# A change to a kernel

A Trainium2 kernel in raw Bass. Each change is traced through the code before it is run; then its result is given, and at the end why.

## The inputs

From the reference program:

~~~python
kernel_name = 'mk_flamingo_gated_d4_seqx_r8_5ba76f'
~~~

The reference program's inputs, by name, type and shape:

~~~text
x: float32 [32, 128, 128]
ctx_1024: float32 [32, 128, 128]
mask_BxS2_ff1: float32 [32, 128]
mask_Bx1xS2_bf1: bool [32, 1, 128]
mask_1x1xSxS2_ff0: float32 [1, 1, 128, 128]
mask_BxS2_ik0: int32 [32, 128]
g_xattn: float32 [4]
g_ffn: float32 [4]
L0_xattn_Wq: float32 [128, 128]
L0_xattn_bq: float32 [128]
L0_xattn_Wk: float32 [128, 128]
L0_xattn_bk: float32 [128]
L0_xattn_Wv: float32 [128, 128]
L0_xattn_bv: float32 [128]
L0_xattn_Wo: float32 [128, 128]
L0_xattn_bo: float32 [128]
L0_ffn_Wg: float32 [8, 128]
L0_ffn_bg: float32 [8]
L0_ffn_bias: float32 [8]
L0_ffn_W1: float32 [8, 512, 128]
L0_ffn_b1: float32 [8, 512]
L0_ffn_W2: float32 [8, 128, 512]
L0_ffn_b2: float32 [8, 128]
L0_ffn_Ws1: float32 [512, 128]
L0_ffn_bs1: float32 [512]
L0_ffn_Ws2: float32 [128, 512]
L0_ffn_bs2: float32 [128]
L1_xattn_wq: float32 [128, 128]
L1_xattn_wk: float32 [128, 128]
L1_xattn_wv: float32 [128, 128]
L1_xattn_ln_gamma: float32 [128]
L1_xattn_ln_beta: float32 [128]
L1_xattn_dense_w: float32 [128, 128]
L1_xattn_dense_b: float32 [128]
L1_ffn_Wr: float32 [128, 8]
L1_ffn_br: float32 [8]
L1_ffn_W1: float32 [8, 128, 256]
L1_ffn_b1: float32 [8, 256]
L1_ffn_W2: float32 [8, 256, 128]
L1_ffn_b2: float32 [8, 128]
L2_xattn_Wq: float32 [128, 128]
L2_xattn_bq: float32 [128]
L2_xattn_Wk: float32 [128, 128]
L2_xattn_bk: float32 [128]
L2_xattn_Wv: float32 [128, 128]
L2_xattn_bv: float32 [128]
L2_xattn_Wo: float32 [128, 128]
L2_xattn_bo: float32 [128]
L2_ffn_router_w: float32 [8, 128]
L2_ffn_w1: float32 [8, 128, 512]
L2_ffn_b1: float32 [8, 512]
L2_ffn_w2: float32 [8, 512, 128]
L2_ffn_b2: float32 [8, 128]
L3_xattn_Wq: float32 [128, 128]
L3_xattn_bq: float32 [128]
L3_xattn_Wk: float32 [128, 128]
L3_xattn_bk: float32 [128]
L3_xattn_Wv: float32 [128, 128]
L3_xattn_bv: float32 [128]
L3_xattn_Wo: float32 [128, 128]
L3_xattn_bo: float32 [128]
L3_ffn_w1: float32 [128, 512]
L3_ffn_b1: float32 [512]
L3_ffn_w2: float32 [512, 128]
L3_ffn_b2: float32 [128]
~~~

## The kernel

This version passes the check below. Parts that the changes do not touch are left out, as marked.

~~~python
import numpy as np
import concourse.bass as bass
from concourse import mybir
from contextlib import ExitStack
F32 = mybir.dt.float32
I32 = mybir.dt.int32
U8 = mybir.dt.uint8
ALU = mybir.AluOpType
ACT = mybir.ActivationFunctionType
AX = mybir.AxisListType.X
P = 128
D = 128
NB = 32
HEADS = 16
HD = D // HEADS
GROUPS = 4
PER = HEADS // GROUPS
# ... lines 18 to 21 left out
EPS = 1e-5
EPS_LN1 = 1e-6
EPS_K = 1e-6
NEG = 1e9
class Batch:
    def __init__(self, i, c):
        self.i, self.c = i, c
        self.n = i * 2 + c if not isinstance(i, int) else 2 * i + c
        self.slot = c % 2
        self.turn = i + c // 2
    def shift(self, k):
        return Batch(self.i, self.c + k)
def wait(eng, sem, value):
    if isinstance(value, int) and value <= 0:
# ... lines 36 to 50 stand in the diff
    return t[:, bass.ds(n * w, w)]
def moments(nc, dve, chain, base, stats, mean, var, total, gap):
    s = stats.rearrange("p (n c) -> p n c", c=6)
    nc.vector.tensor_tensor(mean, s[:, :, 1], s[:, :, 4], ALU.add)
    nc.vector.tensor_tensor(gap, s[:, :, 1], s[:, :, 4], ALU.subtract)
    nc.vector.tensor_tensor(total, s[:, :, 2], s[:, :, 5], ALU.add).then_inc(chain, 1)
    dve.wait_ge(chain, base + 1)
    nc.vector.tensor_scalar(mean, mean, 0.5, None, ALU.mult)
    nc.vector.scalar_tensor_tensor(out=gap, in0=gap, scalar=0.25, in1=gap, op0=ALU.mult, op1=ALU.mult).then_inc(chain, 1)
    dve.wait_ge(chain, base + 2)
    nc.vector.scalar_tensor_tensor(out=var, in0=total, scalar=1.0 / D, in1=gap, op0=ALU.mult, op1=ALU.add).then_inc(chain, 1)
    dve.wait_ge(chain, base + 3)
def rebuild_norm_scale(nc, sem, core, eps):
    chain, ready, root = sem("chain"), sem("var_ready"), sem("root_ready")
    done = sem("rstd_ready")
    with nc.Block() as block:
        @block.vector
        def _(dve):
            moments(nc, dve, chain, 0, core.stats[:], core.mean[:], core.var[:], core.half_sum[:], core.half_gap[:])
            nc.vector.tensor_scalar(core.rstd[:], core.var[:], eps, None, ALU.add).then_inc(ready, 1)
            dve.wait_ge(root, 1)
            nc.vector.reciprocal(core.rstd[:], core.root[:]).then_inc(done, 1)
            dve.wait_ge(done, 1)
        @block.scalar
        def _(act):
            act.wait_ge(ready, 1)
            nc.scalar.activation(core.root[:], core.rstd[:], ACT.Sqrt).then_inc(root, 1)
def softmax_attention(nc, sem, core, w, masked, src):
    ctx_in = [sem("ctx_in0"), sem("ctx_in1")]
    xn_ready = sem("xn_ready")
    xnT_ready, xnT_out = sem("xnT_ready"), sem("xnT_out")
    proj = sem("proj")
    q_out, k_out, v_out = sem("q_out"), sem("k_out"), sem("v_out")
    k_plain, bias_ready = sem("k_plain"), sem("bias_ready")
    scores, biased, top, shifted, expd = sem("scores"), sem("biased"), sem("top"), sem("shifted"), sem("expd")
    turned, probs_out, mixed = sem("turned"), sem("probs_out"), sem("mixed")
    recip, normed = sem("recip"), sem("normed")
    oT_ready, oT_out, y_ready = sem("oT_ready"), sem("oT_out"), sem("y_ready")
# ... lines 89 to 94 stand in the diff
            def load(b):
                wait(sp, proj, b.n - 1)
                sp.dma_start(core.ctxT[b.slot][:], core.ctxT_dram[bass.ds(b.n, 1) if not isinstance(b.n, int) else slice(b.n, b.n + 1)]
                             .rearrange("o d t -> d (o t)")).then_inc(ctx_in[b.slot], 16)
            load(Batch(0, 0))
            load(Batch(0, 1))
            with sp.Fori(0, (NB - 2) // 2) as i:
                for u in (0, 1):
# ... lines 103 to 253 stand in the diff
    proj, chain, var_ready, root_ready = sem("proj"), sem("chain"), sem("var_ready"), sem("root_ready")
    kv_in, kv_ready, qT_ready, qT_out, kv_out = sem("kv_in"), sem("kv_ready"), sem("qT_ready"), sem("qT_out"), sem("kv_out")
    att_ready, att_out, attT_ready, attT_out, y_ready = sem("att_ready"), sem("att_out"), sem("attT_ready"), sem("attT_out"), sem("y_ready")
    S, T, A, O = core.bankS, core.bankT, core.bankA, core.bankO
    B4 = BLOCK
    where = [S[0][:, 0:512], S[0][:, 512:1024], S[1][:, 0:512]]
    L = core.lin
    STEPS = 25
    with nc.Block() as block:
        @block.sync
        def _(sp):
            with sp.Fori(0, NB // B4) as r:
                wait(sp, proj, r)
                sp.dma_start(L.ctxT[:].rearrange("d (b t) -> d b t", b=B4),
                             core.ctxT_dram[bass.ds(r * B4, B4)].rearrange("b d t -> d b t")).then_inc(ctx_in, 16)
        @block.vector
        def _(dve):
            with dve.Fori(0, NB // B4) as r:
# ... lines 272 to 280 left out
                ins.then_inc(xn_ready, 1)
                dve.wait_ge(proj, r + 1)
# ... lines 283 to 289 left out
                nc.vector.tensor_scalar(L.var[:, 0:12], L.var[:, 0:12], EPS_LN1, None, ALU.add).then_inc(var_ready, 1)
# ... lines 291 to 310 left out
                for j in range(B4):
                    src = (A if j < 2 else O)[:, (j % 2) * 256:(j % 2) * 256 + 129]
# ... lines 313 to 339 left out
                dve.wait_ge(y_ready, r + 1)
# ... lines 341 to 348 left out
                nc.vector.tensor_scalar(L.var[:, 0:B4], L.var[:, 0:B4], EPS_LN1, None, ALU.add).then_inc(var_ready, 1)
# ... lines 350 to 357 left out
                xt = core.x[:, bass.ds(r * (B4 * D), B4 * D)]
# ... lines 359 to 365 left out
        def _(act):
            with act.Fori(0, NB // B4) as r:
                act.wait_ge(xnT_ready, r + 1)
                nc.scalar.activation(L.xnT[:], A[:, 0:512], ACT.Copy).then_inc(xnT_out, 1)
                act.wait_ge(var_ready, r * 2 + 1)
                nc.scalar.activation(L.root[:, 0:12], L.var[:, 0:12], ACT.Sqrt).then_inc(root_ready, 1)
                act.wait_ge(qT_ready, r + 1)
                nc.scalar.activation(L.qT[:], S[1][:, 512:1024], ACT.Copy).then_inc(qT_out, 1)
                act.wait_ge(attT_ready, r + 1)
                nc.scalar.activation(L.attT[:], A[:, 0:512], ACT.Copy).then_inc(attT_out, 1)
                act.wait_ge(var_ready, r * 2 + 2)
                nc.scalar.activation(L.root[:, 0:B4], L.var[:, 0:B4], ACT.Sqrt).then_inc(root_ready, 1)
        @block.tensor
        def _(pe):
            with pe.Fori(0, NB // B4) as r:
                pe.wait_ge(xn_ready, r + 1)
                for j in range(B4):
                    last = nc.tensor.transpose(A[:, j * P:(j + 1) * P], L.xn[:, j * D:(j + 1) * D], core.ident[:])
                last.then_inc(xnT_ready, 1)
                pe.wait_ge(ctx_in, r * 16 + 16)
                pe.wait_ge(xnT_out, r + 1)
# ... lines 387 to 389 left out
                last.then_inc(proj, 1)
# ... lines 391 to 411 left out
                last.then_inc(y_ready, 1)
def norm_and_route(nc, sem, core, w):
    xn_ready, xnT_ready, xnT_out, logit_ready, logit_out = (sem("xn_ready"), sem("xnT_ready"), sem("xnT_out"), sem("logit_ready"), sem("logit_out"))
    T, A = core.bankT, [core.bankA, core.bankO]
    routed = w.router is not None
    per = 2 if routed else 1
    with nc.Block() as block:
        @block.vector
        def _(dve):
            with dve.Fori(0, NB // 2) as i:
                for u in (0, 1):
                    n = Batch(i, u)
                    wait(dve, xnT_ready, n.n - 1) if u else wait(dve, xnT_ready, n.i * 2)
                    nc.vector.tensor_scalar(core.xn[u][:], tile_of(core.x, n.n), tile_of(core.mean, n.n, 1),
                                            tile_of(core.rstd, n.n, 1), ALU.subtract, ALU.mult).then_inc(xn_ready, 1)
                if routed:
                    for u in (0, 1):
                        n = Batch(i, u)
                        dve.wait_ge(logit_ready, n.n + 1)
                        nc.vector.tensor_tensor(tile_of(core.logits, n.n, E), A[u][:, 0:E], w.router_bias[:], ALU.add).then_inc(logit_out, 1)
        @block.scalar
        def _(act):
            with act.Fori(0, NB // 2) as i:
                for u in (0, 1):
                    n = Batch(i, u)
                    act.wait_ge(xnT_ready, n.n + 1)
                    if routed:
                        act.wait_ge(logit_ready, i * 2)
                        nc.scalar.activation(core.xnTs[u][:], T[u][:, 0:P], ACT.Copy).then_inc(xnT_out, 1)
                    nc.scalar.activation(tile_of(core.xnT, n.n), T[u][:, 0:P], ACT.Copy).then_inc(xnT_out, 1)
        @block.tensor
        def _(pe):
            with pe.Fori(0, NB // 2) as i:
                for u in (0, 1):
                    n = Batch(i, u)
                    pe.wait_ge(xn_ready, n.n + 1)
                    pe.wait_ge(xnT_out, i * (2 * per))
                    nc.tensor.transpose(T[u][:, 0:P], core.xn[u][:], core.ident[:]).then_inc(xnT_ready, 1)
                if routed:
                    for u in (0, 1):
                        n = Batch(i, u)
                        pe.wait_ge(xnT_out, n.n * 2 + 1)
                        pe.wait_ge(logit_out, i * 2)
                        nc.tensor.matmul(A[u][:, 0:E], core.xnTs[u][:], w.router[:], start=True, stop=True).then_inc(logit_ready, 1)
def route(nc, sem, core, kind, gate):
# ... lines 457 to 462 left out
    with nc.Block() as block:
        @block.vector
        def _(dve):
# ... lines 466 to 485 left out
            else:
                link(nc.vector.tensor_reduce(out=R.top[:], in_=v3(core.logits), op=ALU.max, axis=AX))
                nc.vector.tensor_tensor(v3(R.left), v3(core.logits), row(R.top), ALU.subtract).then_inc(act_in, 1)
# ... lines 489 to 511 left out
        def _(act):
            if kind == "top2":
                nc.scalar.activation(R.prob[:], core.logits[:], ACT.Sigmoid).then_inc(act_out, 1)
            else:
                act.wait_ge(act_in, 1)
                nc.scalar.activation(R.prob[:], R.left[:], ACT.Exp).then_inc(act_out, 1)
        @block.tensor
        def _(pe):
            if kind == "capacity":
                pe.wait_ge(rank_in, 1)
                nc.tensor.matmul(core.bankT[0][:, 0:N], core.upper[:], R.one[:], start=True, stop=True)
                nc.tensor.matmul(core.bankT[1][:, 0:N], core.ones[:], R.one[:], start=True, stop=True).then_inc(rank_ready, 1)
def feed_forward(nc, sem, core, w):
    hidden, hidden_out, y_ready, y_read, added, stats_new = (
        sem("hidden"), sem("hidden_out"), sem("y_ready"), sem("y_read"), sem("added"), sem("stats_new"))
    C, X = w.chunks, w.experts
# ... lines 528 to 533 left out
    with nc.Block() as block:
        @block.tensor
        def _(pe):
            with pe.Fori(0, NBLK // 2) as i:
                for j in range(2 * X + 1):
                    e, half = j % X, j // X
                    for c in range(C):
                        if j < 2 * X:
# ... lines 542 to 546 left out
                            nc.tensor.matmul(H[k % 2][:, 0:W], w.w1[:, (e * C + c) * P:(e * C + c + 1) * P],
                                             core.xnT[:, bass.ds(i * (2 * W) + half * W, W)], start=True, stop=True).then_inc(hidden, 1)
                        if j >= 1:
                            t = j - 1
                            f = t % X
                            if c == 0:
                                pe.wait_ge(hidden_out, i * (2 * X * C) + (t + 1) * C)
                                if t >= 2:
                                    pe.wait_ge(y_read, i * (2 * X) + t - 1)
                                else:
                                    pe.wait_ge(y_read, i * (2 * X))
# ... lines 558 to 561 left out
                            if c == C - 1:
                                last.then_inc(y_ready, 1)
        @block.scalar
        def _(act):
            with act.Fori(0, NBLK // 2) as i:
                for j in steps():
                    e = j % X
                    if j >= 2:
                        act.wait_ge(y_ready, i * (2 * X) + j - 1)
                    else:
                        act.wait_ge(y_ready, i * (2 * X))
                    for c in range(C):
                        k = j * C + c
                        act.wait_ge(hidden, i * (2 * X * C) + k + 1)
                        nc.scalar.activation(core.hidden[j % 2][:, c * W:(c + 1) * W], H[k % 2][:, 0:W], w.act,
                                             bias=w.b1[:, e * C + c:e * C + c + 1]).then_inc(hidden_out, 1)
        @block.vector
        def _(dve):
            with dve.Fori(0, NBLK // 2) as i:
                for j in steps():
                    e, half = j % X, j // X
                    dve.wait_ge(y_ready, i * (2 * X) + j + 1)
# ... lines 584 to 590 left out
                    for q in range(BLOCK):
                        xt = tile_of(core.x, tiles[q])
                        last = nc.vector.scalar_tensor_tensor(out=xt, in0=Y[j % 2][:, q * D:(q + 1) * D], scalar=weight(q), in1=xt,
                                                              op0=ALU.mult, op1=ALU.add)
                    last.then_inc(y_read, 1)
                    dve.wait_ge(y_read, i * (2 * X) + j + 1)
                    for q in range(BLOCK):
                        xt = tile_of(core.x, tiles[q])
# ... lines 599 to 601 left out
                    if e == X - 1:
# ... lines 603 to 606 left out
                        last.then_inc(stats_new, 1)
            dve.wait_ge(stats_new, NBLK)
class Named:
    pass
def program(nc, a, out):
    ctx = ExitStack()
    with ctx:
        phase = [""]
        def sb(name, cols, dt=F32):
            return ctx.enter_context(nc.sbuf_tensor(name, [P, cols], dt))
        taken = []
        def sem(name):
            taken.append(nc.alloc_semaphore(name=f"{phase[0]}_{name}"))
            return taken[-1]
        def give_back():
            with nc.Block() as block:
                @block.sync
                def _(sp):
                    for s in taken:
                        sp.sem_clear(s)
# ... lines 627 to 629 left out
        core = Named()
        core.ctxT_dram = a["ctxT"]
        core.bankA = ctx.enter_context(nc.psum_tensor("bankA", [P, 512], F32))
        core.bankS = [ctx.enter_context(nc.psum_tensor(f"bankS{h}", [P, 1024], F32)) for h in range(2)]
        core.bankT = [ctx.enter_context(nc.psum_tensor(f"bankT{h}", [P, 512], F32)) for h in range(2)]
        core.bankO = ctx.enter_context(nc.psum_tensor("bankO", [P, 512], F32))
        core.x = sb("x", NB * D)
        core.xnT = sb("xnT", NB * P)
        core.key_on = sb("key_on", NB * P)
        core.key_neg = sb("key_neg", NB * P)
        core.stats, core.rstd, core.root = sb("stats", NB * 6), sb("rstd", NB), sb("root", NB)
        core.mean, core.var, core.half_sum, core.half_gap, core.pause = sb("mean", NB), sb("var", NB), sb("half_sum", NB), sb("half_gap", NB), sb("pause", 1)
        core.gate = sb("gate", 8)
        core.ident, core.ones, core.upper = sb("ident", P), sb("ones", P), sb("upper", P)
        core.head_of4, core.own_block, core.own_head = sb("head_of4", PER * P), sb("own_block", D), sb("own_head", HEADS)
        core.perm, core.even16 = sb("perm", P), sb("even16", 2)
# ... lines 646 to 654 stand in the diff
        core.probs = [big[:, s * HEADS * P:(s + 1) * HEADS * P] for s in range(2)]
        core.probsT = [big[:, 2 * HEADS * P + s * PER * P:2 * HEADS * P + (s + 1) * PER * P] for s in range(2)]
        core.hidden = core.probs
        L = core.lin = Named()
        L.xn, L.xnT, L.qkv, L.vx, L.kvm, L.qT = cut(big, (512, 512, 1536, 4 * 129, 4 * 144, 512))
        lin = sb("lin", 3 * 512 + 72 + 36 + 12 + 12 + 12 + 64 + 64)
        L.ctxT, L.attT, L.y, L.stat6, L.mean, L.total, L.gap, L.var, L.root, L.rs, L.z, L.zr = cut(
            lin, (512, 512, 512, 72, 12, 12, 12, 12, 12, 12, 64, 64))
        L.twice, L.turned, L.part, L.att = core.key_on[:, 0:1024], core.key_on[:, 1024:2048], core.key_on[:, 2048:2560], core.key_on[:, 2560:3072]
        core.logits, core.weight = sb("logits", NB * E), sb("weight", NB * E)
        R = core.route = Named()
        R.prob, R.one, R.two, R.mark, R.left = (sb("route_" + name, NB * E) for name in ("prob", "one", "two", "mark", "left"))
        R.top, R.best = sb("route_top", NB), sb("route_best", NB)
# ... lines 668 to 672 left out
        first, chain, own1 = sem("first"), sem("chain"), sem("own1")
# ... lines 674 to 686 left out
        w.gate = 1
        w.wq, w.wk, w.wv, w.wd = (weight_tile(f"w{k}1", D, a[f"w{k}1"]) for k in "qkvd")
        w.gamma, w.beta, w.bd = (weight_tile(n, D, a[n].partition_broadcast(P)) for n in ("gamma", "beta", "bd1"))
        w.em = weight_tile("em", NB, a["em"])
        src = weight_tile("src", P, a["src"])
# ... lines 692 to 700 left out
        loads.append((ffn[0].router_bias[:], a["bg0"].partition_broadcast(P)))
        loads.append((extra[:], a["bias0"].partition_broadcast(P)))
        loads.append((ffn[1].router_bias[:], a["br1"].partition_broadcast(P)))
        loads.append((core.gate[:, 0:4], a["g_xattn"].partition_broadcast(P)))
        loads.append((core.gate[:, 4:8], a["g_ffn"].partition_broadcast(P)))
        loads.append((core.x[:].rearrange("p (n d) -> p n d", d=D), a["x"].rearrange("n p d -> p n d")))
        with nc.Block() as block:
            @block.sync
            def _(sp):
                for dst, s in loads:
                    sp.dma_start(dst, s).then_inc(loaded, 16)
                sp.wait_ge(loaded, 16 * len(loads))
            @block.gpsimd
# ... lines 714 to 720 stand in the diff
                pool.memset(core.head_of4[:], 1.0)
                pool.memset(core.own_block[:], 1.0)
                pool.memset(core.own_head[:], 1.0)
                pool.iota(core.countdown[:], pattern=[[0, NB], [-1, E]], base=E, channel_multiplier=0,
                          allow_small_or_imprecise_dtypes=True).then_inc(const0, 1)
                pool.wait_ge(const0, 1)
                pool.affine_select(out=core.ident[:], in_=core.ident[:], compare_op=ALU.not_equal, fill=1.0, base=0,
                                   pattern=[[-1, P]], channel_multiplier=1).then_inc(const1, 1)
                pv = core.perm[:].rearrange("p (h a) -> p h a", h=HEADS)
                pool.affine_select(out=pv, in_=pv, compare_op=ALU.not_equal, fill=1.0, base=0,
                                   pattern=[[-1, HEADS], [-HEADS, P // HEADS]], channel_multiplier=1).then_inc(const1, 1)
                pool.affine_select(out=core.upper[:], in_=core.ones[:], compare_op=ALU.is_ge, fill=0.0, base=0,
                                   pattern=[[1, P]], channel_multiplier=-1).then_inc(const1, 1)
# ... lines 734 to 741 left out
            def _(dve):
                dve.wait_ge(const2, 2)
                hs = core.own_head[:].rearrange("p (g s) -> p s g", s=PER)
                nc.vector.tensor_reduce(out=core.top[:, 0:PER], in_=hs, op=ALU.max, axis=AX).then_inc(chain, 1)
                nc.vector.tensor_reduce(out=core.even16[:], in_=core.own_head[:].rearrange("p (q r s) -> p r q s", r=2, s=2), op=ALU.max,
                                        axis=mybir.AxisListType.XY).then_inc(chain, 1)
                dve.wait_ge(chain, 1)
                nc.vector.tensor_tensor(core.head_of4[:].rearrange("p (s k) -> p s k", k=P), core.head_of4[:].rearrange("p (s k) -> p s k", k=P),
                                        core.top[:, 0:PER].rearrange("p (s o) -> p s o", o=1).to_broadcast([P, PER, P]), ALU.mult).then_inc(chain, 1)
                dve.wait_ge(loaded, 16 * len(loads))
                nc.vector.tensor_tensor(ffn[0].router_bias[:], ffn[0].router_bias[:], extra[:], ALU.add).then_inc(chain, 1)
                nc.vector.memset(ffn[2].router_bias[:], 0.0).then_inc(chain, 1)
                for l in (0, 2, 3):
                    nc.vector.tensor_scalar(W[l].bq[:], W[l].bq[:], float(HD) ** -0.5, None, ALU.mult).then_inc(chain, 1)
                with dve.Fori(0, NB) as n:
                    nc.vector.bn_stats(tile_of(core.stats, n, 6), tile_of(core.x, n)).then_inc(first, 1)
                dve.wait_ge(first, NB)
                dve.wait_ge(chain, 8)
            @block.scalar
            def _(act):
                act.wait_ge(loaded, 16 * len(loads))
                nc.scalar.activation(core.gate[:], core.gate[:], ACT.Tanh).then_inc(gate_done, 1)
        def load_weights(l):
# ... lines 765 to 770 left out
            with nc.Block() as block:
                @block.sync
                def _(sp):
                    for dst, s in parts:
                        sp.dma_start(dst, s).then_inc(landed, 16)
                    sp.wait_ge(landed, 16 * len(parts))
        def load_mask(l):
# ... lines 778 to 780 left out
            with nc.Block() as block:
                @block.sync
                def _(sp):
                    sp.dma_start(raw, a[f"mask{l}"].partition_broadcast(P)).then_inc(landed, 16)
                @block.vector
                def _(dve):
                    dve.wait_ge(landed, 16)
                    nc.vector.tensor_scalar(core.key_on[:], raw, 0.0, None, ALU.not_equal).then_inc(on, 1)
                    dve.wait_ge(on, 1)
                    nc.vector.tensor_scalar(core.key_neg[:], core.key_on[:], -1.0, NEG, ALU.add, ALU.mult).then_inc(neg, 1)
                    dve.wait_ge(neg, 1)
        for l in range(4):
# ... lines 793 to 800 left out
            else:
# ... lines 802 to 804 left out
                softmax_attention(nc, sem, core, W[l], l >= 2, src if l == 3 else None)
# ... lines 806 to 817 left out
        with nc.Block() as block:
            @block.sync
            def _(sp):
                sp.dma_start(out.rearrange("n p d -> p n d"), core.x[:].rearrange("p (n d) -> p n d", d=D)).then_inc(stored, 16)
                sp.wait_ge(stored, 16)
# ... lines 823 to 825 left out
def linear_attention_setup(nc, sem, core):
    done = sem("ones_column")
    with nc.Block() as block:
        @block.vector
        def _(dve):
            nc.vector.memset(core.lin.vx[:], 1.0).then_inc(done, 1)
            dve.wait_ge(done, 1)
def laid_out(inputs):
# ... lines 834 to 849 left out
    def first(m):
# ... lines 851 to 854 left out
    def bias(m):
# ... lines 856 to 883 left out
~~~

## The check

Each version is built for the chip and then run in the instruction-level simulator with its race detector on. The run must end, and the outputs must be finite and agree with the reference within bounds. A version can fail by a data race, a semaphore race, a deadlock, NaN or inf, wrong values, a read of memory that it has not written, or a refusal by the build. The simulator fills memory that was never written with NaN and refuses most reads of bytes that still belong to an earlier tile.

## Change 1, to the kernel above

~~~diff
--- before.py
+++ after.py
@@ -36,15 +36,15 @@
         return
     eng.wait_ge(sem, value)
 def pipelined(eng, step):
-    step(Batch(0, -1), False, False, True)
-    step(Batch(0, 0), False, True, True)
-    step(Batch(0, 1), True, True, True)
-    step(Batch(0, 2), True, True, True)
-    with eng.Fori(0, (NB - 4) // 2) as i:
+    for c in range(-2, 4):
+        step(Batch(0, c))
+    with eng.Fori(0, (NB - 6) // 2) as i:
         for u in (0, 1):
-            step(Batch(i, 3 + u), True, True, True)
-    step(Batch(0, NB - 1), True, True, False)
-    step(Batch(0, NB), True, False, False)
+            step(Batch(i, 4 + u))
+    for c in range(NB - 2, NB + 2):
+        step(Batch(0, c))
+def exists(b):
+    return not isinstance(b.n, int) or 0 <= b.n < NB
 def tile_of(t, n, w=D):
     if isinstance(n, int):
         return t[:, n * w:(n + 1) * w]
@@ -89,6 +89,7 @@
     y_read, x_new, stats_new = sem("y_read"), sem("x_new"), sem("stats_new")
     A, S, T, O = core.bankA, core.bankS, core.bankT, core.bankO
     q_norm = float(HD) ** -0.5
+    heads8 = lambda a: a.rearrange("p (h k) -> p h k", k=P)
     with nc.Block() as block:
         @block.sync
         def _(sp):
@@ -103,151 +104,185 @@
                     load(Batch(i, 2 + u))
         @block.vector
         def _(dve):
-            def step(b, back, middle, front):
-                n, c = b.shift(1), b.shift(-1)
-                if front:
-                    wait(dve, xnT_ready, n.n - 1)
-                    nc.vector.tensor_scalar(core.xn[n.slot][:], tile_of(core.x, n.n), tile_of(core.mean, n.n, 1),
-                                            tile_of(core.rstd, n.n, 1), ALU.subtract, ALU.mult).then_inc(xn_ready, 1)
-                if middle and masked:
+            def norm_x(n):
+                wait(dve, xnT_ready, n.n - 1)
+                nc.vector.tensor_scalar(core.xn[n.slot][:], tile_of(core.x, n.n), tile_of(core.mean, n.n, 1),
+                                        tile_of(core.rstd, n.n, 1), ALU.subtract, ALU.mult).then_inc(xn_ready, 1)
+            def norm_o(n):
+                o = O[:, 0:HEADS * (HD + 1)].rearrange("p (h c) -> p h c", c=HD + 1)
+                wait(dve, mixed, n.n * 4 + 4)
+                nc.vector.reciprocal(core.recip[:], o[:, :, HD]).then_inc(recip, 1)
+                wait(dve, recip, n.n + 1)
+                wait(dve, oT_ready, n.n)
+                nc.vector.tensor_tensor(core.o[:].rearrange("p (h c) -> p h c", c=HD), o[:, :, 0:HD],
+                                        core.recip[:].rearrange("p (h o) -> p h o", o=1).to_broadcast([P, HEADS, HD]), ALU.mult).then_inc(normed, 1)
+            def keys_values(n):
+                wait(dve, proj, n.n + 1)
+                wait(dve, scores, n.n * 2 - 2)
+                kz = core.kz[n.slot][:].rearrange("p (s k) -> p s k", k=P)
+                ms = core.head_of4[:].rearrange("p (s k) -> p s k", k=P)
+                if masked:
+                    nc.vector.scalar_tensor_tensor(out=core.k[:], in0=T[0][:, 0:P], scalar=w.bk[:, 0:1],
+                                                   in1=tile_of(core.key_on, n.n), op0=ALU.add, op1=ALU.mult).then_inc(k_plain, 1)
+                    wait(dve, k_plain, n.n + 1)
+                    nc.vector.tensor_tensor(kz, core.k[:].rearrange("p (o k) -> p o k", o=1).to_broadcast([P, PER, P]),
+                                            ms, ALU.mult).then_inc(k_out, 1)
+                else:
+                    nc.vector.scalar_tensor_tensor(out=kz, in0=T[0][:, 0:P].rearrange("p (o k) -> p o k", o=1).to_broadcast([P, PER, P]),
+                                                   scalar=w.bk[:, 0:1], in1=ms, op0=ALU.add, op1=ALU.mult).then_inc(k_out, 1)
+                wait(dve, mixed, n.n * 4 - 4)
+                nc.vector.tensor_tensor(core.v[n.slot][:].rearrange("p (h c) -> p h c", c=HD + 1)[:, :, 0:HD],
+                                        T[0][:, P:2 * P].rearrange("p (h c) -> p h c", c=HD),
+                                        w.bv[:].rearrange("p (h c) -> p h c", c=HD), ALU.add).then_inc(v_out, 1)
+            def softmax(n, hf):
+                if hf == 0 and masked:
                     if src is None:
-                        nc.vector.tensor_copy(core.bias[:], tile_of(core.key_neg, b.n)).then_inc(bias_ready, 1)
+                        nc.vector.tensor_copy(core.bias[:], tile_of(core.key_neg, n.n)).then_inc(bias_ready, 1)
                     else:
-                        nc.vector.tensor_tensor(core.bias[:], tile_of(core.key_neg, b.n), src[:], ALU.add).then_inc(bias_ready, 1)
-                    wait(dve, bias_ready, b.n + 1)
-                if middle:
-                    for hf in range(2):
-                        wait(dve, scores, b.n * 2 + hf + 1)
-                        wait(dve, turned, b.n * 4 - 4)
-                        half = core.probs[b.slot][:, hf * 1024:(hf + 1) * 1024]
-                        source = S[hf][:]
-                        if masked:
-                            nc.vector.tensor_tensor(half.rearrange("p (h k) -> p h k", k=P), source.rearrange("p (h k) -> p h k", k=P),
-                                                    core.bias[:].rearrange("p (o k) -> p o k", o=1).to_broadcast([P, 8, P]), ALU.add).then_inc(biased, 1)
-                            wait(dve, biased, b.n * 2 + hf + 1)
-                            source = half
-                        m = core.top[:, hf * 8:hf * 8 + 8]
-                        nc.vector.tensor_reduce(out=m, in_=source.rearrange("p (h k) -> p h k", k=P), op=ALU.max,
-                                                axis=AX).then_inc(top, 1)
-                        wait(dve, top, b.n * 2 + hf + 1)
-                        nc.vector.tensor_tensor(half.rearrange("p (h k) -> p h k", k=P), source.rearrange("p (h k) -> p h k", k=P),
-                                                m.rearrange("p (h o) -> p h o", o=1).to_broadcast([P, 8, P]), ALU.subtract).then_inc(shifted, 1)
-                if back:
-                    o = O[:, 0:HEADS * (HD + 1)].rearrange("p (h c) -> p h c", c=HD + 1)
-                    wait(dve, mixed, c.n * 4 + 4)
-                    nc.vector.reciprocal(core.recip[:], o[:, :, HD]).then_inc(recip, 1)
-                    wait(dve, recip, c.n + 1)
-                    wait(dve, oT_ready, c.n)
-                    nc.vector.tensor_tensor(core.o[:].rearrange("p (h c) -> p h c", c=HD), o[:, :, 0:HD],
-                                            core.recip[:].rearrange("p (h o) -> p h o", o=1).to_broadcast([P, HEADS, HD]), ALU.mult).then_inc(normed, 1)
-                if front:
-                    wait(dve, proj, n.n + 1)
-                    wait(dve, scores, n.n * 2)
-                    kz = core.kz[:].rearrange("p (s k) -> p s k", k=P)
-                    ms = core.head_of4[:].rearrange("p (s k) -> p s k", k=P)
-                    if masked:
-                        nc.vector.scalar_tensor_tensor(out=core.k[:], in0=A[:, 256:384], scalar=w.bk[:, 0:1],
-                                                       in1=tile_of(core.key_on, n.n), op0=ALU.add, op1=ALU.mult).then_inc(k_plain, 1)
-                        wait(dve, k_plain, n.n + 1)
-                        nc.vector.tensor_tensor(kz, core.k[:].rearrange("p (o k) -> p o k", o=1).to_broadcast([P, PER, P]),
-                                                ms, ALU.mult).then_inc(k_out, 1)
-                    else:
-                        nc.vector.scalar_tensor_tensor(out=kz, in0=A[:, 256:384].rearrange("p (o k) -> p o k", o=1).to_broadcast([P, PER, P]),
-                                                       scalar=w.bk[:, 0:1], in1=ms, op0=ALU.add, op1=ALU.mult).then_inc(k_out, 1)
-                    wait(dve, mixed, n.n * 4 - 4)
-                    nc.vector.tensor_tensor(core.v[n.slot][:].rearrange("p (h c) -> p h c", c=HD + 1)[:, :, 0:HD],
-                                            A[:, 384:512].rearrange("p (h c) -> p h c", c=HD),
-                                            w.bv[:].rearrange("p (h c) -> p h c", c=HD), ALU.add).then_inc(v_out, 1)
-                if back:
-                    xt = tile_of(core.x, c.n)
-                    wait(dve, x_new, c.n)
-                    wait(dve, y_ready, c.n + 1)
-                    nc.vector.tensor_tensor(core.y[:], O[:, 384:512], w.bo[:], ALU.add).then_inc(y_read, 1)
-                    wait(dve, y_read, c.n + 1)
-                    nc.vector.scalar_tensor_tensor(out=xt, in0=core.y[:], scalar=core.gate[:, w.gate:w.gate + 1], in1=xt,
-                                                   op0=ALU.mult, op1=ALU.add).then_inc(x_new, 1)
-                    if not (isinstance(c.n, int) and c.n == 0):
-                        nc.vector.bn_stats(tile_of(core.stats, c.n - 1, 6), tile_of(core.x, c.n - 1)).then_inc(stats_new, 1)
+                        nc.vector.tensor_tensor(core.bias[:], tile_of(core.key_neg, n.n), src[:], ALU.add).then_inc(bias_ready, 1)
+                    wait(dve, bias_ready, n.n + 1)
+                wait(dve, scores, n.n * 2 + hf + 1)
+                wait(dve, turned, n.n * 4 - 4)
+                half = core.probs[n.slot][:, hf * 1024:(hf + 1) * 1024]
+                source = S[hf][:]
+                if masked:
+                    nc.vector.tensor_tensor(heads8(half), heads8(source), core.bias[:].rearrange("p (o k) -> p o k", o=1).to_broadcast([P, 8, P]),
+                                            ALU.add).then_inc(biased, 1)
+                    wait(dve, biased, n.n * 2 + hf + 1)
+                    source = half
+                m = core.top[:, hf * 8:hf * 8 + 8]
+                nc.vector.tensor_reduce(out=m, in_=heads8(source), op=ALU.max, axis=AX).then_inc(top, 1)
+                wait(dve, top, n.n * 2 + hf + 1)
+                nc.vector.tensor_tensor(heads8(half), heads8(source), m.rearrange("p (h o) -> p h o", o=1).to_broadcast([P, 8, P]),
+                                        ALU.subtract).then_inc(shifted, 1)
+            def add_to_x(n):
+                xt = tile_of(core.x, n.n)
+                wait(dve, x_new, n.n)
+                wait(dve, y_ready, n.n + 1)
+                nc.vector.tensor_tensor(core.y[:], O[:, 384:512], w.bo[:], ALU.add).then_inc(y_read, 1)
+                wait(dve, y_read, n.n + 1)
+                nc.vector.scalar_tensor_tensor(out=xt, in0=core.y[:], scalar=core.gate[:, w.gate:w.gate + 1], in1=xt,
+                                               op0=ALU.mult, op1=ALU.add).then_inc(x_new, 1)
+                if not (isinstance(n.n, int) and n.n == 0):
+                    nc.vector.bn_stats(tile_of(core.stats, n.n - 1, 6), tile_of(core.x, n.n - 1)).then_inc(stats_new, 1)
+            def step(b):
+                if exists(b.shift(2)):
+                    norm_x(b.shift(2))
+                if exists(b.shift(-2)):
+                    norm_o(b.shift(-2))
+                if exists(b.shift(1)):
+                    keys_values(b.shift(1))
+                if exists(b):
+                    softmax(b, 0)
+                if exists(b.shift(-2)):
+                    add_to_x(b.shift(-2))
+                if exists(b):
+                    softmax(b, 1)
             pipelined(dve, step)
             dve.wait_ge(x_new, NB)
             nc.vector.bn_stats(tile_of(core.stats, NB - 1, 6), tile_of(core.x, NB - 1)).then_inc(stats_new, 1)
             dve.wait_ge(stats_new, NB)
         @block.scalar
         def _(act):
-            def step(b, back, middle, front):
-                n, c = b.shift(1), b.shift(-1)
-                if back:
+            def step(b):
+                first, n, c, o = b.shift(2), b.shift(1), b.shift(-1), b.shift(-2)
+                if exists(n):
+                    wait(act, proj, n.n + 1)
+                    wait(act, scores, n.n * 2 - 2)
+                    if exists(first):
+                        wait(act, xnT_ready, first.n + 1)
+                    for g in range(GROUPS):
+                        r = slice(32 * g, 32 * g + 32)
+                        nc.scalar.activation(core.qz[n.slot][r, g * P:(g + 1) * P], A[r, 128:256], ACT.Identity,
+                                             bias=w.bq[r, 0:1], scale=q_norm).then_inc(q_out, 1)
+                if exists(first):
+                    wait(act, xnT_ready, first.n + 1)
+                    wait(act, proj, first.n - 1)
+                    nc.scalar.activation(core.xnTs[first.slot][:], A[:, 0:128], ACT.Copy).then_inc(xnT_out, 1)
+                if exists(o):
+                    wait(act, oT_ready, o.n + 1)
+                    wait(act, y_ready, o.n)
+                    nc.scalar.activation(core.oT[:], A[:, 256:384], ACT.Copy).then_inc(oT_out, 1)
+                if exists(c):
                     for g in range(GROUPS):
                         wait(act, turned, c.n * 4 + g + 1)
                         wait(act, mixed, c.n * 4 + g - 1)
                         nc.scalar.activation(core.probsT[g % 2][:], T[g % 2][:], ACT.Copy).then_inc(probs_out, 1)
-                if front:
-                    wait(act, xnT_ready, n.n + 1)
-                    nc.scalar.activation(core.xnT1[:], A[:, 0:128], ACT.Copy).then_inc(xnT_out, 1)
-                if back:
-                    wait(act, oT_ready, c.n + 1)
-                    nc.scalar.activation(core.oT[:], O[:, 256:384], ACT.Copy).then_inc(oT_out, 1)
-                if middle:
+                if exists(b):
                     for hf in range(2):
                         wait(act, shifted, b.n * 2 + hf + 1)
                         half = core.probs[b.slot][:, hf * 1024:(hf + 1) * 1024]
                         nc.scalar.activation(half, half, ACT.Exp).then_inc(expd, 1)
-                if front:
-                    wait(act, v_out, n.n + 1)
-                    wait(act, scores, n.n * 2)
-                    for g in range(GROUPS):
-                        r = slice(32 * g, 32 * g + 32)
-                        nc.scalar.activation(core.qz[r, g * P:(g + 1) * P], A[r, 128:256], ACT.Identity,
-                                             bias=w.bq[r, 0:1], scale=q_norm).then_inc(q_out, 1)
             pipelined(act, step)
         @block.tensor
         def _(pe):
-            def step(b, back, middle, front):
-                n, c = b.shift(1), b.shift(-1)
-                if middle:
-                    wait(pe, q_out, b.n * 4 + 4)
-                    wait(pe, k_out, b.n + 1)
-                    for hf in range(2):
-                        wait(pe, shifted, b.n * 2 + hf - 1)
-                        for g in (2 * hf, 2 * hf + 1):
-                            last = nc.tensor.matmul(S[hf][:, (g % 2) * 512:(g % 2) * 512 + 512], core.qz[:, g * P:(g + 1) * P],
-                                                    core.kz[:], start=True, stop=True)
-                        last.then_inc(scores, 1)
-                def turn(g):
-                    wait(pe, expd, c.n * 2 + g // 2 + 1)
-                    wait(pe, probs_out, c.n * 4 + g - 1)
-                    for s in range(PER):
-                        h = g * PER + s
-                        last = nc.tensor.transpose(T[g % 2][:, s * P:(s + 1) * P], core.probs[c.slot][:, h * P:(h + 1) * P], core.ident[:])
-                    last.then_inc(turned, 1)
-                def mix(g):
-                    wait(pe, probs_out, c.n * 4 + g + 1)
-                    for s in range(PER):
-                        h = g * PER + s
-                        last = nc.tensor.matmul(O[:, h * 9:h * 9 + 9], core.probsT[g % 2][:, s * P:(s + 1) * P],
-                                                core.v[c.slot][:, h * 9:h * 9 + 9], start=True, stop=True)
-                    last.then_inc(mixed, 1)
-                if back:
-                    wait(pe, v_out, c.n + 1)
-                    wait(pe, y_read, c.n)
-                    turn(0), turn(1), mix(0), turn(2), mix(1), turn(3), mix(2), mix(3)
-                if front:
-                    wait(pe, q_out, n.n * 4)
-                    wait(pe, v_out, n.n)
-                    wait(pe, xn_ready, n.n + 1)
-                    nc.tensor.transpose(A[:, 0:128], core.xn[n.slot][:], core.ident[:]).then_inc(xnT_ready, 1)
-                if back:
-                    wait(pe, normed, c.n + 1)
-                    nc.tensor.transpose(O[:, 256:384], core.o[:], core.ident[:]).then_inc(oT_ready, 1)
-                if front:
-                    wait(pe, ctx_in[n.slot], (n.turn + 1) * 16)
-                    wait(pe, xnT_out, n.n + 1)
-                    nc.tensor.matmul(A[:, 128:256], w.wq[:], core.xnT1[:], start=True, stop=True)
-                    nc.tensor.matmul(A[:, 256:384], w.wk[:], core.ctxT[n.slot][:], start=True, stop=True)
-                    nc.tensor.matmul(A[:, 384:512], core.ctxT[n.slot][:], w.wv[:], start=True, stop=True).then_inc(proj, 1)
-                if back:
-                    wait(pe, oT_out, c.n + 1)
+            def project(n):
+                wait(pe, ctx_in[n.slot], (n.turn + 1) * 16)
+                wait(pe, xnT_out, n.n + 1)
+                wait(pe, oT_out, n.n - 3)
+                wait(pe, probs_out, n.n * 4 - 8)
+                wait(pe, v_out, n.n)
+                nc.tensor.matmul(A[:, 128:256], w.wq[:], core.xnTs[n.slot][:], start=True, stop=True)
+                nc.tensor.matmul(T[0][:, 0:P], w.wk[:], core.ctxT[n.slot][:], start=True, stop=True)
+                nc.tensor.matmul(T[0][:, P:2 * P], core.ctxT[n.slot][:], w.wv[:], start=True, stop=True).then_inc(proj, 1)
+            def turn_x(n):
+                wait(pe, xn_ready, n.n + 1)
+                wait(pe, oT_out, n.n - 4)
+                wait(pe, q_out, n.n * 4 - 4)
+                nc.tensor.transpose(A[:, 0:128], core.xn[n.slot][:], core.ident[:]).then_inc(xnT_ready, 1)
+            def score(n, g):
+                if g == 0:
+                    wait(pe, q_out, n.n * 4 + 4)
+                    wait(pe, k_out, n.n + 1)
+                if g % 2 == 0:
+                    wait(pe, shifted, n.n * 2 + g // 2 - 1)
+                last = nc.tensor.matmul(S[g // 2][:, (g % 2) * 512:(g % 2) * 512 + 512], core.qz[n.slot][:, g * P:(g + 1) * P],
+                                        core.kz[n.slot][:], start=True, stop=True)
+                if g % 2:
+                    last.then_inc(scores, 1)
+            def turn(n, g):
+                if g == 0:
+                    wait(pe, v_out, n.n + 3 if exists(n.shift(2)) else NB)
+                wait(pe, expd, n.n * 2 + g // 2 + 1)
+                wait(pe, probs_out, n.n * 4 + g - 1)
+                for s in range(PER):
+                    h = g * PER + s
+                    last = nc.tensor.transpose(T[g % 2][:, s * P:(s + 1) * P], core.probs[n.slot][:, h * P:(h + 1) * P], core.ident[:])
+                last.then_inc(turned, 1)
+            def mix(n, g):
+                wait(pe, probs_out, n.n * 4 + g + 1)
+                if g == 0:
+                    wait(pe, y_read, n.n)
+                for s in range(PER):
+                    h = g * PER + s
+                    last = nc.tensor.matmul(O[:, h * 9:h * 9 + 9], core.probsT[g % 2][:, s * P:(s + 1) * P],
+                                            core.v[n.slot][:, h * 9:h * 9 + 9], start=True, stop=True)
+                last.then_inc(mixed, 1)
+            def step(b):
+                first, n, c, o = b.shift(2), b.shift(1), b.shift(-1), b.shift(-2)
+                if exists(n):
+                    project(n)
+                if exists(first):
+                    turn_x(first)
+                if exists(b):
+                    score(b, 0)
+                    score(b, 1)
+                if exists(o):
+                    wait(pe, normed, o.n + 1)
+                    if exists(n):
+                        wait(pe, q_out, n.n * 4 + 4)
+                    if exists(first):
+                        wait(pe, xnT_out, first.n + 1)
+                    nc.tensor.transpose(A[:, 256:384], core.o[:], core.ident[:]).then_inc(oT_ready, 1)
+                if exists(b):
+                    score(b, 2)
+                if exists(o):
+                    wait(pe, oT_out, o.n + 1)
                     nc.tensor.matmul(O[:, 384:512], core.oT[:], w.wo[:], start=True, stop=True).then_inc(y_ready, 1)
+                if exists(b):
+                    score(b, 3)
+                if exists(c):
+                    turn(c, 0), turn(c, 1), mix(c, 0), turn(c, 2), mix(c, 1), turn(c, 3), mix(c, 2), mix(c, 3)
             pipelined(pe, step)
 def linear_attention(nc, sem, core, w):
     ctx_in, xn_ready, xnT_ready, xnT_out = sem("ctx_in"), sem("xn_ready"), sem("xnT_ready"), sem("xnT_out")
@@ -646,9 +681,10 @@
         core.countdown = sb("countdown", NB * E)
         core.ctxT = [sb(f"ctxT{s}", P) for s in range(2)]
         core.xn = [sb(f"xn{s}", D) for s in range(2)]
-        core.xnT1, core.bias, core.top, core.recip = sb("xnT1", P), sb("bias", P), sb("top", HEADS), sb("recip", HEADS)
+        core.bias, core.top, core.recip = sb("bias", P), sb("top", HEADS), sb("recip", HEADS)
         core.xnTs = [sb(f"xnTs{s}", P) for s in range(2)]
-        core.k, core.kz, core.qz = sb("k", P), sb("kz", PER * P), sb("qz", GROUPS * P)
+        core.k = sb("k", P)
+        core.kz, core.qz = [sb(f"kz{s}", PER * P) for s in range(2)], [sb(f"qz{s}", GROUPS * P) for s in range(2)]
         core.v = [sb(f"v{s}", HEADS * (HD + 1)) for s in range(2)]
         core.o, core.oT, core.y = sb("o", D), sb("oT", P), sb("y", D)
         big = sb("big", 2 * HEADS * P + 2 * PER * P)
@@ -714,7 +750,8 @@
             def _(pool):
                 pool.memset(core.ones[:], 1.0)
                 pool.memset(core.ident[:], 0.0)
-                pool.memset(core.qz[:], 0.0)
+                pool.memset(core.qz[0][:], 0.0)
+                pool.memset(core.qz[1][:], 0.0)
                 pool.memset(core.perm[:], 0.0)
                 pool.memset(core.v[0][:], 1.0)
                 pool.memset(core.v[1][:], 1.0)
~~~

### Trace

1. The diff by hunk.
   - `pipelined`: steps run b = -2..3, then a loop for 4..29, then 30..33; `exists` replaces the three flags.
   - `heads8`: a view helper only.
   - DVE part: split into `norm_x`, `norm_o`, `keys_values`, `softmax`, `add_to_x`. K and V are now read from T[0][:, 0:256], and kz has two slots.
   - ACT part: Q goes into qz[slot], the x transpose goes into xnTs[slot], and oT is read from A[:, 256:384].
   - PE part: split into `project`, `turn_x`, `score`, `turn`, `mix`, with new waits on `v_out`, `oT_out`, `probs_out`, `q_out`.
   - Allocation: xnT1 removed, kz and qz doubled. Pool memsets: qz[0] and qz[1] cleared.

2. Step range. NB = 32, so the Fori has (32 - 6) // 2 = 13 trips and b = 2i + 4 + u, giving 4..29. In the loop b - 2 is at least 2 and b + 2 at most 31, so treating a symbolic n as existing is right. The edge steps use integers, so `exists` tests 0 <= n < 32. Batches 0..31 each appear once in every role. For c = -2, `c % 2` is 0, so slots stay consistent. This closes.

3. Step b = -2. Only batch 0 as `first` exists.
   - DVE `norm_x(0)` has no positive wait; xn_ready = 1.
   - PE `turn_x(0)` waits xn_ready >= 1 and writes A[:, 0:128]; xnT_ready = 1.
   - ACT waits xnT_ready >= 1 and writes xnTs[0]; xnT_out = 1.

4. Step b = -1. n = 0, first = 1.
   - PE `project(0)` needs ctx_in[0] >= 16 and xnT_out >= 1; the `v_out` wait is 0. It writes A[:, 128:256] and T[0][:, 0:256]; proj = 1.
   - DVE `norm_x(1)` waits xnT_ready >= 0; xn_ready = 2. PE `turn_x(1)` then runs; xnT_ready = 2.
   - ACT needs proj >= 1 and xnT_ready >= 2, so its read of bank A comes after both PE writes. q_out = 4, then xnT_out = 2.
   - DVE `keys_values(0)` needs proj >= 1; its `scores` and `mixed` waits are negative. k_out = 1, v_out = 1.

   Nothing blocks.

5. Step b = 0. n = 1, first = 2.
   - PE `project(1)` needs xnT_out >= 2 and v_out >= 1. ACT posts the second xnT_out after its four Q reads, and the Trainium skill calls the ScalarE queue strict FIFO, so A[:, 128:256] is free. T[0] is free because v_out = 1 follows the K read on the DVE. proj = 2.
   - `turn_x(2)` needs xn_ready >= 3, posted by `norm_x(2)` after xnT_ready >= 1, and q_out >= 4. xnT_ready = 3.
   - `score(0, 0..3)` needs q_out >= 4 and k_out >= 1. scores = 2. No `c` or `o` exists.
   - DVE `keys_values(1)`: proj >= 2, scores >= 0, mixed >= 0; k_out = 2, v_out = 2. `softmax(0, 0)` and `softmax(0, 1)`: shifted = 2.
   - ACT: proj >= 2, xnT_ready >= 3; q_out = 8, xnT_out = 3, expd = 2.

   Nothing blocks here either. S[0] and S[1] lie in different banks, so PE on S[1] beside DVE on S[0] raises no conflict.

6. Step b = 1, front part. PE `project(2)` needs xnT_out >= 3, oT_out >= -1, probs_out >= 0, v_out >= 2: all met, proj = 3. T[0] now holds K and V of batch 2. `turn_x(3)` needs xn_ready >= 4, posted by `norm_x(3)` after xnT_ready >= 2, and q_out >= 8: met. The `score(1, g)` calls need q_out >= 8, k_out >= 2, and shifted >= 1 then 2: met, so scores = 4. PE reaches `turn(c, 0)` with c = 0.

7. Can `turn(0, 0)` start? Its first line is `wait(pe, v_out, n.n + 3 if exists(n.shift(2)) else NB)`. Batch 2 exists, so the conditional argument is 3. v_out is 2 after batches 0 and 1, and its only increment is the V write in `keys_values`. The third must come from `keys_values(2)`, in DVE step 1. The wait protects T[0]: batch 2's K and V sit where turn g = 0 would write.

8. Can `keys_values(2)` post that increment? It waits proj >= 3 (met) and scores >= 2 (met), writes kz[0], and posts k_out = 3. Then `wait(dve, mixed, n.n * 4 - 4)` with n = 2 asks mixed >= 4. The V tile has two slots, `core.v[n.slot]`, so batch 2 overwrites batch 0's V, and 4 means all four mixes of batch 0 are done.

9. Who posts `mixed`? Only `last.then_inc(mixed, 1)` in `mix`. The first is `mix(c, 0)` in PE step 1, issued after `turn(c, 0), turn(c, 1)`. No `mix` ran earlier, because c = -1 at b = 0 fails `exists(c)`. So mixed = 0 while PE stands at v_out >= 3.
   PE waits for the DVE's third v_out, and the DVE waits for PE's fourth `mixed`. Each wait precedes the needed increment in its own engine's program order. Is there another source? Neither SP nor ACT increments either semaphore.

10. Does an off-by-one undo this? A wait of n + 2 would be met, but n.n + 3 for batch 0 is 3. For general c the two waits are v_out >= c + 3, and mixed >= 4(c + 2) - 4 = 4c + 4, which needs the mixes of c. The cycle is thus structural and independent of timing. It applies to masked and unmasked use, since the V write stands after the `if masked` branch.

11. Could another failure come earlier? The kz[0] rewrite waits scores >= 2. The qz[0] rewrite for n = 2 waits scores >= 2, and both qz tiles are cleared by the memsets. The xnTs[1] rewrite for first = 3 waits proj >= 2. Each new PSUM slice is within 512 columns. In bank A, ACT's Q read for n = 2 waits xnT_ready >= 4, after `project(2)` and `turn_x(3)`. PE touches A next only with `o`, absent here. No race appears before the block.

12. Allocation: kz and qz add 4096 B per partition and xnT1 returns 512 B, a net 3584 B. Some sizes stand in omitted lines, so the total cannot be formed; the large visible buffers come to well under the 208 KiB budget. No operand of an unsupported kind is added: GpSimd writes only SBUF, and PSUM is read by ACT and DVE.

13. Weighing. One fault is certain on every schedule: in the first softmax layer, at step b = 1, `turn(0, 0)` waits for v_out 3 while the DVE waits for mixed 4. Earlier accesses are ordered. The forecast is a hang.

Verdict before the run: it deadlocks (chance of passing: 2 in 100).

### Result

The version deadlocked.

~~~text
DeadlockException: Deadlock detected!
simulate(): machine quiescent with 15 timeline(s) still parked — deadlock:
  Core 0: PE waits for DVE, DVE waits for PE.
  The program has branches, so an instruction said to be still to come may never run.
  Core 0: PE is stuck at I-927 (EventSemaphore, just before kernel.py:250): att0_v_out (Sem121) is 2 and must be >= 3. DVE I-289 (Te
~~~

## Trying a fix

Steps 7 to 10 found this: `att0_v_out` at 2, needed at 3, is PE's `turn(0, 0)` wait; the cut DVE part fits `mixed` >= 4. Batch 2's V must leave T[0] before batch 0's slot frees, so a staging tile fits; slots modulo three do not suit a two-step unroll.

~~~diff
--- before.py
+++ after.py
@@ -82,5 +82,5 @@
     proj = sem("proj")
     q_out, k_out, v_out = sem("q_out"), sem("k_out"), sem("v_out")
-    k_plain, bias_ready = sem("k_plain"), sem("bias_ready")
+    k_plain, bias_ready, v_kept = sem("k_plain"), sem("bias_ready"), sem("v_kept")
     scores, biased, top, shifted, expd = sem("scores"), sem("biased"), sem("top"), sem("shifted"), sem("expd")
     turned, probs_out, mixed = sem("turned"), sem("probs_out"), sem("mixed")
@@ -131,8 +131,13 @@
                     nc.vector.scalar_tensor_tensor(out=kz, in0=T[0][:, 0:P].rearrange("p (o k) -> p o k", o=1).to_broadcast([P, PER, P]),
                                                    scalar=w.bk[:, 0:1], in1=ms, op0=ALU.add, op1=ALU.mult).then_inc(k_out, 1)
-                wait(dve, mixed, n.n * 4 - 4)
-                nc.vector.tensor_tensor(core.v[n.slot][:].rearrange("p (h c) -> p h c", c=HD + 1)[:, :, 0:HD],
+                wait(dve, v_kept, n.n)
+                nc.vector.tensor_tensor(core.v_new[:].rearrange("p (h c) -> p h c", c=HD),
                                         T[0][:, P:2 * P].rearrange("p (h c) -> p h c", c=HD),
                                         w.bv[:].rearrange("p (h c) -> p h c", c=HD), ALU.add).then_inc(v_out, 1)
+            def keep_v(n):
+                wait(dve, v_out, n.n + 1)
+                wait(dve, mixed, n.n * 4 - 4)
+                nc.vector.tensor_copy(core.v[n.slot][:].rearrange("p (h c) -> p h c", c=HD + 1)[:, :, 0:HD],
+                                      core.v_new[:].rearrange("p (h c) -> p h c", c=HD)).then_inc(v_kept, 1)
             def softmax(n, hf):
                 if hf == 0 and masked:
@@ -171,4 +176,6 @@
                 if exists(b.shift(-2)):
                     norm_o(b.shift(-2))
+                if exists(b):
+                    keep_v(b)
                 if exists(b.shift(1)):
                     keys_values(b.shift(1))
@@ -254,4 +261,5 @@
                 if g == 0:
                     wait(pe, y_read, n.n)
+                    wait(pe, v_kept, n.n + 1)
                 for s in range(PER):
                     h = g * PER + s
@@ -688,4 +696,5 @@
         core.v = [sb(f"v{s}", HEADS * (HD + 1)) for s in range(2)]
         core.o, core.oT, core.y = sb("o", D), sb("oT", P), sb("y", D)
+        core.v_new = sb("v_new", D)
         big = sb("big", 2 * HEADS * P + 2 * PER * P)
         core.probs = [big[:, s * HEADS * P:(s + 1) * HEADS * P] for s in range(2)]
~~~

`v_out` now means V has left T[0], with no `mixed` wait before it in `keys_values`. `keep_v(b)` fills the slot one step later, after the mixes of b - 2 that `norm_o(b - 2)` already awaited, and before `keys_values(b + 1)` refills `v_new`. Cost: one copy, one semaphore and 512 B per partition. The left-out semaphore handling and faults hidden beyond step b = 1 are the remaining risk; following the waits to b = 33 shows no further cycle, so a pass is likely. Chance of passing: 86 in 100.

The patched version passed the check.

The pass confirms that the cycle is gone and that no later fault shows in the check; the patched version was not run on a chip. The patch cures the fault and keeps the deeper pipeline, both slots per tile and K and V in T[0]. It gives up V's direct write from PSUM into its slot: each batch now takes one more DVE copy. No run tested a hunk alone.

## Why change 1 failed

The rule comes from the code: an engine's wait must not stand before an increment of its own that the other engine needs first. Before the change K and V lay in bank A, apart from the turns' banks. PE asked `v_out` only for `c.n + 1` before the turns, and it projected the next batch after the mixes.

A chip would be harmed too: by the code neither `v_out` nor `mixed` can rise, and the Trainium skill's page on debugging hangs lists an unsatisfiable set of semaphore waits as a cause of hangs. A chip run: not run.

The trace in hindsight. Steps 7 to 10 decided it, and they hold. The message confirms PE's side and that PE and DVE wait on each other. The printed part does not give the DVE's semaphore, so step 8 rests on the code and on the patched version, which moves that wait behind the `v_out` post. Step 12 left the space total open because of omitted lines; the program reached the simulator, which settles that doubt. Step 11's claim of no race applies only before the block; accesses after that point were not run in the failing version, and the patched version passed through them.

To carry over. When the stages of a software pipeline or the buffers between them are moved, write each engine's waits for the first steps and for one middle step with their batch offsets. Check that no wait needs a post which itself depends, directly or through other engines, on work that the waiting engine issues after that wait. Here the wait was for batch c + 2's `v_out`, and the work was batch c's mixes.
